# A change to a kernel

A Trainium2 kernel in raw Bass. Each change is traced through the code before it is run; then its result is given, and at the end why.

## The inputs

From the reference program:

~~~python
kernel_name = 'mk_decoder_preln_d4_seqx_r8_040d6f'
~~~

The reference program's inputs, by name, type and shape:

~~~text
x: float32 [8, 128, 128]
ctx_1024: float32 [8, 128, 128]
mask_BxS2_bf1: bool [8, 128]
L0_attn_ln_w: float32 [128]
L0_attn_ln_b: float32 [128]
L0_attn_W_in: float32 [128, 512]
L0_attn_conv_w: float32 [256, 1, 4]
L0_attn_conv_b: float32 [256]
L0_attn_W_xproj: float32 [256, 136]
L0_attn_W_dt: float32 [8, 256]
L0_attn_b_dt: float32 [256]
L0_attn_A_log: float32 [256, 64]
L0_attn_D: float32 [256]
L0_attn_W_out: float32 [256, 128]
L0_xattn_W_q: float32 [128, 128]
L0_xattn_W_kv: float32 [128, 256]
L0_xattn_W_c: float32 [128, 128]
L0_ffn_gate_weight: float32 [8, 128]
L0_ffn_w_gate: float32 [8, 64, 128]
L0_ffn_w_up: float32 [8, 64, 128]
L0_ffn_w_down: float32 [8, 128, 64]
L0_ffn_ws_gate: float32 [128, 128]
L0_ffn_ws_up: float32 [128, 128]
L0_ffn_ws_down: float32 [128, 128]
L1_attn_qkv_w: float32 [384, 128]
L1_attn_qkv_b: float32 [384]
L1_attn_proj_w: float32 [128, 128]
L1_attn_proj_b: float32 [128]
L1_attn_rel_pos_emb: float32 [255, 128]
L1_xattn_W: float32 [128, 256]
L1_xattn_b: float32 [128]
L1_ffn_Wg: float32 [128, 16]
L1_ffn_bg: float32 [16]
L1_ffn_bias: float32 [16]
L1_ffn_W1: float32 [16, 128, 256]
L1_ffn_b1: float32 [16, 256]
L1_ffn_W2: float32 [16, 256, 128]
L1_ffn_b2: float32 [16, 128]
L2_attn_wq: float32 [128, 128]
L2_attn_wk: float32 [128, 32]
L2_attn_wv: float32 [128, 32]
L2_attn_wo: float32 [128, 128]
L2_xattn_w_sim: float32 [384]
L2_xattn_b_sim: float32 [1]
L2_xattn_W_qv: float32 [512, 128]
L2_xattn_b_qv: float32 [128]
L2_ffn_ln1_w: float32 [128]
L2_ffn_ln1_b: float32 [128]
L2_ffn_ln2_w: float32 [128]
L2_ffn_ln2_b: float32 [128]
L2_ffn_Wqkv: float32 [128, 384]
L2_ffn_bqkv: float32 [384]
L2_ffn_Wo: float32 [128, 128]
L2_ffn_bo: float32 [128]
L2_ffn_gate_W: float32 [128, 8]
L2_ffn_fc1_w: float32 [8, 512, 128]
L2_ffn_fc1_b: float32 [8, 512]
L2_ffn_fc2_w: float32 [8, 128, 512]
L2_ffn_fc2_b: float32 [8, 128]
L3_attn_W_attn: float32 [128, 256]
L3_attn_b_attn: float32 [256]
L3_attn_W_k2: float32 [128, 128]
L3_attn_b_k2: float32 [128]
L3_attn_W_proj: float32 [128, 128]
L3_attn_b_proj: float32 [128]
L3_xattn_Wq: float32 [128, 128]
L3_xattn_bq: float32 [128]
L3_xattn_Wk: float32 [128, 128]
L3_xattn_bk: float32 [128]
L3_xattn_Wv: float32 [128, 128]
L3_xattn_bv: float32 [128]
L3_xattn_Wo: float32 [128, 128]
L3_xattn_bo: float32 [128]
L3_ffn_shared_up: float32 [512, 128]
L3_ffn_shared_gate: float32 [512, 128]
L3_ffn_shared_down: float32 [128, 512]
L3_ffn_routed_up: float32 [7, 512, 128]
L3_ffn_routed_gate: float32 [7, 512, 128]
L3_ffn_routed_down: float32 [7, 128, 512]
L3_ffn_router_w: float32 [7, 128]
~~~

## The kernel

This version passes the check below. Parts that the changes do not touch are left out, as marked.

~~~python
from contextlib import ExitStack
import numpy as np
import concourse.bass as bass
from concourse import mybir
F32 = mybir.dt.float32
BF16 = mybir.dt.bfloat16
U8 = mybir.dt.uint8
U32 = mybir.dt.uint32
I32 = mybir.dt.int32
ACT = mybir.ActivationFunctionType
ALU = mybir.AluOpType
AX = mybir.AxisListType
B, S, D = 8, 128, 128
T = B * S
# ... lines 15 to 17 left out
NG = H // HG
# ... lines 19 to 22 left out
IC = INNER // 128
# ... lines 24 to 306 left out
def attention_inputs(nc, m, parts, v_source=None, v_weight=None, v_bias=None, turn=None, fresh=False):
    call = m.n_proj
    slots = 2 if turn else 4
    units = [(j, half) for j in range(len(parts)) for half in range(2)]
    with ExitStack() as ctx:
        ps = [[ctx.enter_context(nc.psum_tensor(f"in_ps{call}_{i}_{k}", [128, HALF], F32))
               for k in range(2 if turn else 1)] for i in range(slots)]
        pv = ctx.enter_context(nc.psum_tensor(f"val_ps{call}", [S, B, D], F32))
        if turn:
# ... lines 316 to 325 left out
        def _(pe):
            def product(u):
# ... lines 328 to 330 left out
                for k, w in enumerate(weights[:2 if turn else 1]):
# ... lines 332 to 351 left out
        def _(dve):
            if turn:
                for u, (j, half) in enumerate(units):
# ... lines 355 to 357 left out
                    nc.vector.tensor_tensor(out, product[0], turn[0](half), ALU.mult)
                    nc.vector.tensor_tensor(swapped[u][:], product[1], turn[1](half), ALU.mult).then_inc(m.evac, 1)
# ... lines 360 to 366 left out
        def _(pool):
# ... lines 368 to 370 left out
            if turn:
# ... lines 372 to 376 left out
        def _(act):
            if not turn:
# ... lines 379 to 386 left out
def attend(nc, m, QT, KT, O, bias, beside=None):
# ... lines 388 to 390 left out
    UNITS = B * NG
    with ExitStack() as ctx:
# ... lines 393 to 414 left out
        def _(pe):
# ... lines 416 to 427 left out
            def turn(u):
# ... lines 429 to 443 left out
            def turn_back(b):
                pe.wait_ge(m.po_copied, B0 + b + 1)
                if b >= 1:
                    pe.wait_ge(m.out_done, B0 + b)
                for g in range(NG):
                    t = nc.tensor.transpose(back[:, g, :], POs[b % 2][:, g, :], ident)
                t.then_inc(m.turned_back, 1)
# ... lines 451 to 458 left out
            for u in range(0, UNITS, 2):
                turn(u)
                turn(u + 1)
                if u + 4 < UNITS:
                    add_bias(u + 4)
                    add_bias(u + 5)
                if u % NG == 2 and u >= NG:
                    turn_back(u // NG - 1)
                if u + 4 < UNITS:
# ... lines 468 to 472 left out
            weigh(UNITS - 2)
            weigh(UNITS - 1)
            turn_back(B - 1)
        @block.vector
        def _(dve):
# ... lines 478 to 495 left out
            for u in range(0, UNITS, 2):
                copy(u)
                copy(u + 1)
                for k in (u + 4, u + 5):
                    if k < UNITS:
# ... lines 501 to 505 left out
        def _(act):
# ... lines 507 to 520 left out
            for u in range(0, UNITS, 2):
# ... lines 522 to 527 left out
    Y = m.X if target is None else target
# ... lines 529 to 533 left out
        py = ctx.enter_context(nc.psum_tensor(f"tail_y{n}", [S, B, D], F32))
# ... lines 535 to 626 left out
        py = ctx.enter_context(nc.psum_tensor(f"sum_y{m.n_proj}", [S, B, D], F32))
# ... lines 628 to 766 left out
                            dve.wait_ge(x_copied, h * IC + c + 1)
                        else:
                            dve.wait_ge(steps.sem, before[c])
                        out = conv[:, c, cols[h]].rearrange("p (b s) -> p b s", b=HB)
                        tap = padded[c][:, h * HB:(h + 1) * HB, k:k + S]
                        if k == 0:
                            t = nc.vector.tensor_scalar(out, tap, conv_w[:, c, 0:1], m.w("conv_b")[:, c:c + 1],
                                                        ALU.mult, ALU.add)
                        else:
                            t = nc.vector.scalar_tensor_tensor(out=out, in0=tap, scalar=conv_w[:, c, k:k + 1],
                                                               in1=out, op0=ALU.mult, op1=ALU.add)
                        if k == TAPS - 1:
                            t.then_inc(conv_done, 1)
                        else:
                            before[c] = steps.inc(t)
            at = lambda a, h: a[:, :, cols[h]]
            for h in halves:
                dve.wait_ge(delta_copied, (h + 1) * IC)
                nc.vector.scalar_tensor_tensor(out=at(low, h), in0=at(delta, h), scalar=-1.0, in1=at(delta, h),
                                               op0=ALU.mult, op1=ALU.min).then_inc(low_ready, 1)
            for h in halves:
                dve.wait_ge(e_ready, h + 1)
                nc.vector.tensor_scalar(at(w, h), at(e, h), 1.0, None, ALU.add).then_inc(w_ready, 1)
            v = []
            for h in halves:
                dve.wait_ge(w_ready, h + 1)
                v.append(steps.inc(nc.vector.scalar_tensor_tensor(out=at(low, h), in0=at(w, h), scalar=-1.0, in1=at(e, h),
                                                                  op0=ALU.add, op1=ALU.subtract)))
            for h in halves:
                dve.wait_ge(steps.sem, v[h])
                dve.wait_ge(ln_ready, h + 1)
                v[h] = steps.inc(nc.vector.tensor_tensor(at(low, h), at(ln_w, h), at(low, h), ALU.subtract))
            for h in halves:
                dve.wait_ge(steps.sem, v[h])
                nc.vector.scalar_tensor_tensor(out=at(delta, h), in0=at(delta, h), scalar=0.0, in1=at(low, h),
                                               op0=ALU.max, op1=ALU.add).then_inc(delta_ready, 1)
                dve.wait_ge(delta_ready, h + 1)
                nc.vector.tensor_tensor(at(du, h), at(delta, h), at(u, h), ALU.mult).then_inc(du_ready, 1)
        @block.gpsimd
        def _(pool):
            for c in range(IC):
                nc.gpsimd.memset(padded[c][:, :, 0:TAPS - 1], 0.0).then_inc(pads_ready, 1)
            nc.gpsimd.tensor_tensor(m.X[:], m.X[:], m.XN[:], ALU.add)
            nc.gpsimd.memset(Cz[:], 0.0)
            pool.wait_ge(a_ready, 1)
            for c in range(IC):
                nc.gpsimd.tensor_tensor(A_pairs[:, c, :, :, :].rearrange("p i j n -> p (i j) n"),
                                        bcast_mid(A[:, c, :], 2 * QUADS), bcast_last(m.w("pair_rows"), STATE), ALU.mult)
                nc.gpsimd.tensor_scalar(D_order[:, c, :], m.w("order"), m.w("Dskip")[:, c:c + 1], None, ALU.mult)
def mamba_output(nc, m, gate, y):
    W_out = m.w("W_out").rearrange("p (c n) -> p c n", c=IC)
    with ExitStack() as ctx:
        py = ctx.enter_context(nc.psum_tensor("mamba_y", [S, B, D], F32))
        norm = Norm(nc, m, ctx, m.X, m.XN)
        early = EarlyWork(nc, m, ctx, norm.ps)
        gated = m.sem("mamba_gated")
        block = ctx.enter_context(nc.Block())
        base = m.n_proj
        m.n_proj += 2
        @block.vector
        def _(dve):
            for half in range(2):
                at = slice(half * HALF, (half + 1) * HALF)
                for c in range(IC):
                    nc.vector.tensor_tensor(y[:, c, at], y[:, c, at], gate[:, c, at], ALU.mult).then_inc(gated, 1)
        @block.tensor
        def _(pe):
            for b in range(B):
                if b % 4 == 0:
                    pe.wait_ge(gated, 2 * (b // 4 + 1))
                for c in range(IC):
                    t = nc.tensor.matmul(py[:, b, :], y[:, c, b * S:(b + 1) * S], W_out[:, c, :], start=(c == 0),
                                         stop=(c == IC - 1))
                if b % 4 == 3:
                    t.then_inc(m.proj, 1)
        early.emit(block)
        def add(dve, half):
            dve.wait_ge(m.proj, base + half + 1)
            bs = slice(4 * half, 4 * half + 4)
            return m.dve_steps.sem, m.dve_steps.inc(
# ... lines 847 to 853 stand in the diff
        h = [m.small_pack[:, 0:S * PAIRS], sb("h1", [128, S * PAIRS])[:]]
        at_token = [a.rearrange("p (x t) -> p x t", t=S) for a in h]
        flat = lambda a: a.rearrange("p b d -> p (b d)")
        ring = [flat(m.XN[:]), m.XNT[:], flat(m.O[:]), flat(m.masked_cos[:]), flat(m.masked_sin[:]),
                flat(m.pos_bias[:, 0:H // 2, :]), flat(m.pos_bias[:, H // 2:, :])]
        R = len(ring)
        ring = [a.rearrange("p (s i t) -> p s i t", s=2, i=4) for a in ring]
        Ys = [sb(f"Ys{k}", [128, 2, PAIRS]) for k in range(2)]
        decay = [ctx.enter_context(nc.psum_tensor(f"decay{k}", [128, 2, 4, S], F32)) for k in range(DEEP)]
        Y = ctx.enter_context(nc.psum_tensor("Y", [128, 4, 2, PAIRS], F32))
        YT = ctx.enter_context(nc.psum_tensor("YT", [128, 4, S], F32))
        spread_loaded = [m.sem(f"spread_loaded{k}") for k in range(R)]
        multiplied, decayed, fed, scanned, c_placed, summed, sum_copied, sum_turned, y_copied, zeroed = (
            m.sem(f"scan_{n}") for n in ("multiplied", "decayed", "fed", "scanned", "c_placed", "summed",
                                         "sum_copied", "sum_turned", "y_copied", "zeroed"))
        place = lambda k: (k // (2 * PER), k // PER % 2, k % PER // 4, k % 4)
        block = ctx.enter_context(nc.Block())
        @block.sync
        def _(sp):
            rows = m.dram["du_rows"]
            for k in range(TILES):
                b, c, side, q = place(k)
                if k % (TILES // 2) == 0:
                    sp.wait_ge(du_stored[k // (TILES // 2)], 16 * IC)
                if k >= R:
                    sp.wait_ge(scanned, k - R + 1)
                first = ((b * IC + c) * 128 + 64 * side + 8 * q) * S
                for j in range(2):
                    sp.dma_start(ring[k % R][64 * j:64 * j + 64],
                                 bass.AP(rows.tensor, rows.offset + first + 4 * j * S,
                                         [[0, 64], [32 * S, 2], [S, 4], [1, S]])).then_inc(spread_loaded[k % R], 16)
            sp.wait_ge(summed, UNITS - 1)
            sp.dma_start(m.small_pack[:], m.dram["small"]).then_inc(m.loaded_small, 16)
        @block.gpsimd
        def _(pool):
            for k in range(TILES):
                b = place(k)[0]
                pool.wait_ge(spread_loaded[k % R], 32 * (k // R + 1))
                x = ring[k % R].rearrange("p s i t -> p (s i) t")
                nc.gpsimd.tensor_tensor(x, x, bcast_mid(B2[:, b * S:(b + 1) * S], PER), ALU.mult).then_inc(fed, 1)
        @block.tensor
        def _(pe):
            def multiply(k):
                b, c, side, q = place(k)
                if k >= DEEP:
                    pe.wait_ge(scanned, k - DEEP + 1)
                else:
                    pe.wait_ge(zeroed, DEEP)
                for i in range(4):
                    for s in range(2):
                        g = 2 * side + s
                        strip = slice(32 * g, 32 * g + 32)
                        t = nc.tensor.matmul(
                            decay[k % DEEP][:, s, i, 1:S],
                            A_pairs[strip, c, 4 * q + i, :, :].rearrange("p j n -> p (j n)"),
                            delta[strip, c, b * S + 1:(b + 1) * S], start=True, stop=True)
                t.then_inc(multiplied, 1)
            def gather(n, part):
                b = n // IC
                if part == 0:
                    pe.wait_ge(scanned, (n + 1) * PER)
# ... lines 915 to 927 stand in the diff
                pe.wait_ge(sum_copied, n + 1)
                if n >= 2:
                    pe.wait_ge(y_copied, n - 1)
                for j in range(2):
                    rows = slice(64 * j, 64 * j + 64)
                    for half in range(2):
                        at = slice(64 * half, 64 * half + 64)
                        nc.tensor.matmul(YT[rows, n % 2, at], D_order[:, c, rows],
                                         u[:, c, b * S + 64 * half:b * S + 64 * half + 64], start=True, stop=False)
# ... lines 937 to 949 stand in the diff
                if b:
                    act.wait_ge(summed, IC * b)
                for j in range(2):
                    rows = slice(64 * j, 64 * j + 64)
                    first = Cz[rows, 0, j:j + 1]
                    window = bass.AP(first.tensor, first.offset, [first.ap[0], [16 * 32, 8], [34, 16]])
                    t = nc.scalar.activation(window, C2[rows, b * S:(b + 1) * S].rearrange("p (i m) -> p i m", i=8),
                                             ACT.Copy)
                t.then_inc(c_placed, 1)
            def copy_sum(n):
                act.wait_ge(summed, n + 1)
                nc.scalar.activation(Ys[n % 2][:], Y[:, n % 2, :, :], ACT.Copy).then_inc(sum_copied, 1)
            def copy_y(n):
                b, c = n // IC, n % IC
                if n == 0:
                    for stored in du_stored:
                        act.wait_ge(stored, 16 * IC)
# ... lines 967 to 983 stand in the diff
                nc.vector.memset(decay[k][:, :, :, 0:1], 0.0).then_inc(zeroed, 1)
            for k in range(TILES):
                n = k // PER
                out = h[n % 2][:, k % PER * T:(k % PER + 1) * T]
                dve.wait_ge(decayed, k + 1)
                dve.wait_ge(fed, k + 1)
                if n >= 2 and k % PER == 0:
                    dve.wait_ge(summed, n - 1)
                nc.vector.tensor_tensor_scan(out, decay[k % DEEP][:].rearrange("p s i t -> p (s i t)"),
                                             ring[k % R].rearrange("p s i t -> p (s i t)"), 0.0, ALU.mult,
                                             ALU.add).then_inc(scanned, 1)
class Route:
    def __init__(self, nc, m, ctx, E, weight, kind, comb, rows=(), onehot=None, ps=None):
        self.nc, self.m, self.E, self.weight, self.kind, self.comb, self.rows = nc, m, E, weight, kind, comb, rows
        self.onehot = onehot
        self.n = n = m.n_route
        m.n_route += 1
        self.EP = EP = 16 if E > 8 else 8
        sb = lambda name, shape, dt=F32: ctx.enter_context(nc.sbuf_tensor(f"{name}_r{n}", shape, dt))
        self.val, self.eq = sb("val", [S, B, EP]), sb("eq", [S, B, EP])
        self.best, self.index = sb("best", [S, B, 8]), sb("index", [S, B, 8], U32)
        self.indexf, self.wt, self.tmp = sb("indexf", [S, B, 2]), sb("wt", [S, B, 2]), sb("tmp", [S, B])
        self.ps = ps if ps is not None else ctx.enter_context(nc.psum_tensor(f"logits{n}", [S, B, EP], F32))
    def emit(self, block):
        nc, m, n, E, EP, kind, comb = self.nc, self.m, self.n, self.E, self.EP, self.kind, self.comb
        val, eq, best, index, indexf = self.val, self.eq, self.best, self.index, self.indexf
        wt, tmp, ps = self.wt, self.tmp, self.ps
        v = {}
        @block.vector
        def _(dve):
            steps = m.dve_steps
            dve.wait_ge(m.logits_done, n + 1)
            if kind == "sigmoid":
                dve.wait_ge(m.route_exped, n + 1)
                steps.done(dve, nc.vector.tensor_scalar(val[:], val[:], 1.0, None, ALU.add))
                steps.done(dve, nc.vector.reciprocal(val[:], val[:]))
            elif kind == "softmax_all":
                steps.done(dve, nc.vector.memset(val[:], -1.0))
                steps.done(dve, nc.vector.tensor_reduce(tmp[:], ps[:, :, 0:E], AX.X, ALU.max))
                v["shifted"] = steps.inc(nc.vector.tensor_tensor(val[:, :, 0:E], ps[:, :, 0:E], bcast_last(tmp[:], E),
                                                                 ALU.subtract))
                dve.wait_ge(m.route_exped, n + 1)
                steps.done(dve, nc.vector.tensor_reduce(tmp[:], val[:, :, 0:E], AX.X, ALU.add))
                steps.done(dve, nc.vector.reciprocal(tmp[:], tmp[:]))
                steps.done(dve, nc.vector.tensor_tensor(val[:, :, 0:E], val[:, :, 0:E], bcast_last(tmp[:], E),
                                                        ALU.mult))
            else:
                steps.done(dve, nc.vector.tensor_copy(val[:], ps[:]))
                for row in self.rows:
                    steps.done(dve, nc.vector.tensor_tensor(val[:], val[:], bcast_mid(row, B), ALU.add))
            for b in range(B):
                k = steps.inc(nc.vector.max(best[:, b, :], val[:, b, :]))
            dve.wait_ge(steps.sem, k)
            if kind == "softmax_two":
                v["second"] = steps.inc(nc.vector.tensor_tensor(tmp[:], best[:, :, 1], best[:, :, 0], ALU.subtract))
            for b in range(B):
                k = steps.inc(nc.vector.max_index(index[:, b, :], best[:, b, :], val[:, b, :]))
            dve.wait_ge(steps.sem, k)
            steps.done(dve, nc.vector.tensor_copy(indexf[:], index[:, :, 0:2]))
            if self.onehot is not None:
                for k in range(2):
                    v["onehot"] = steps.inc(nc.vector.tensor_tensor(
                        self.onehot[:].rearrange("p e (k b) -> p k b e", k=2)[:, k], bcast_mid(m.w("iota16")[:, 0:EP], B),
                        bcast_last(indexf[:, :, k], EP), ALU.is_equal))
            if kind in ("sigmoid", "softmax_all"):
                eps, times = (1e-20, 2.5) if kind == "sigmoid" else (1e-9, 1.0)
                steps.done(dve, nc.vector.scalar_tensor_tensor(out=tmp[:], in0=best[:, :, 0], scalar=eps,
                                                               in1=best[:, :, 1], op0=ALU.add, op1=ALU.add))
                steps.done(dve, nc.vector.reciprocal(tmp[:], tmp[:]))
                for k in range(2):
                    steps.done(dve, nc.vector.scalar_tensor_tensor(
                        out=wt[:, :, k], in0=best[:, :, k], scalar=times, in1=tmp[:], op0=ALU.mult, op1=ALU.mult))
            else:
                dve.wait_ge(m.route_exped, n + 1)
                steps.done(dve, nc.vector.tensor_scalar(wt[:, :, 0], tmp[:], 1.0, None, ALU.add))
                steps.done(dve, nc.vector.reciprocal(wt[:, :, 0], wt[:, :, 0]))
                steps.done(dve, nc.vector.tensor_tensor(wt[:, :, 1], wt[:, :, 0], tmp[:], ALU.mult))
            for k in range(2 if self.onehot is None else 0):
                out = comb if k == 0 else eq[:]
                steps.done(dve, nc.vector.tensor_tensor(out, bcast_mid(m.w("iota16")[:, 0:EP], B),
# ... lines 1064 to 1088 left out
def sparse_stage(nc, m, layer, routed, FC, kind, func, weights, source, rows=(), b2=None, gated=False, last=False,
                 residual=None, affine=None):
    E, EP = routed, 16 if routed > 8 else 8
# ... lines 1092 to 1105 left out
    with ExitStack() as ctx:
        sb = lambda name, shape, dt=F32: ctx.enter_context(nc.sbuf_tensor(f"{name}_s{call}", shape, dt))
        bank = lambda name: ctx.enter_context(nc.psum_tensor(f"{name}_s{call}", [128, HALF], F32))
# ... lines 1109 to 1115 left out
        W = [space[:, i * WIDTH:(i + 1) * WIDTH] for space in dead for i in range(space.shape[1] // WIDTH)]
        W += [sb(f"W{i}", [128, WIDTH])[:] for i in range(2)]
        DEEP = len(W)
# ... lines 1119 to 1124 left out
        Y = [bank(f"Y{i}") for i in range(2)]
# ... lines 1126 to 1131 left out
        else:
            comb, part, combT = sb("comb", [S, B, EP]), sb("part", [S, B, EP]), sb("combT", [EP, T])
# ... lines 1134 to 1142 left out
        w_loaded = [sem(f"w_loaded{i}_") for i in range(DEEP)]
# ... lines 1144 to 1162 left out
        def _(sp):
            def fetch(j):
                e = sp.value_load(expert_i[0:1, j:j + 1], min_val=0, max_val=E - 1)
                if j >= DEEP:
                    sp.wait_ge(downed.sem, downed.at(j - DEEP + 1))
                sp.dma_start(W[j % DEEP], weights[bass.ds(e, 1)].squeeze(0)).then_inc(w_loaded[j % DEEP].sem, w_loaded[j % DEEP].by(16))
# ... lines 1169 to 1171 left out
            for j in range(min(DEEP, NB)):
# ... lines 1173 to 1177 left out
            for j in range(DEEP, NB):
# ... lines 1179 to 1209 left out
        def _(pe):
            def turn(q):
# ... lines 1212 to 1218 left out
            def up(j):
                u = BESIDE + j
                pe.wait_ge(w_loaded[j % DEEP].sem, w_loaded[j % DEEP].at(16 * (j // DEEP + 1)))
# ... lines 1222 to 1225 left out
                for fc in range(FC):
                    at = slice(fc * 128, (fc + 1) * 128)
                    t = nc.tensor.matmul(G[u % UPS][:, at], W[j % DEEP][:, at], x, start=True, stop=True)
                for fc in range(FC if gated else 0):
                    at = slice(fc * 128, (fc + 1) * 128)
                    t = nc.tensor.matmul(U[u % UPS][:, at], W[j % DEEP][:, F + fc * 128:F + (fc + 1) * 128], x,
                                         start=True, stop=True)
                t.then_inc(up_done.sem, up_done.by(1))
            def to_down(j):
# ... lines 1235 to 1237 left out
                for fc in range(FC):
                    t = nc.tensor.matmul(Y[j % 2][:, 0:D], hid[j % HIDS][:, fc, :],
                                         W[j % DEEP][:, down + fc * 128:down + (fc + 1) * 128],
# ... lines 1241 to 1288 left out
            turn(0)
            for j in range(NB):
                up(j)
                if j % 4 == 1 and j // 4 + 1 < len(GROUPS):
                    turn(j // 4 + 1)
# ... lines 1294 to 1298 left out
        def _(act):
# ... lines 1300 to 1308 left out
            else:
# ... lines 1310 to 1313 left out
                for j in range(NB):
# ... lines 1315 to 1317 left out
                    for fc in range(FC):
                        t = nc.scalar.activation(hid[j % HIDS][:, fc, :], G[j % UPS][:, fc * 128:(fc + 1) * 128], func,
                                                 bias=W[j % DEEP][:, down + F + fc:down + F + fc + 1])
                    t.then_inc(acted.sem, acted.by(1))
        @block.vector
        def _(dve):
# ... lines 1324 to 1376 left out
            else:
                oh = onehot[:].rearrange("p e (k b) -> p k b e", k=2)
                v = steps.inc(nc.vector.tensor_tensor(comb[:], oh[:, 0], bcast_last(route.wt[:, :, 0], EP), ALU.mult))
                v = steps.inc(nc.vector.tensor_tensor(part[:], oh[:, 1], bcast_last(route.wt[:, :, 1], EP), ALU.mult))
                dve.wait_ge(steps.sem, v)
                nc.vector.tensor_tensor(comb[:], comb[:], part[:], ALU.add).then_inc(comb_ready.sem, comb_ready.by(1))
# ... lines 1383 to 1483 left out
def cross_attention0(nc, m):
    m.V = m.sb("V", [S, B, H, 32])
    m.pos_parts = [m.sb(f"pos_part{k}", [S, H, S], BF16) for k in range(3)]
    with ExitStack() as ctx:
# ... lines 1488 to 1490 left out
        attention_inputs(nc, m, [(QT, m.XNT, m.w("L0x_q"), m.w("L0x_qs")), (KT, m.CT, m.w("L0x_k"), m.w("L0x_ks"))],
                         m.CT, m.w("L0x_v"), turn=(four(m.masked_cos), four(m.masked_sin)), fresh=True)
# ... lines 1493 to 1495 left out
        def split_bias(pool, k):
# ... lines 1497 to 1500 left out
            elif k < 4:
                part = m.pos_parts[k - 1]
                m.pool_steps.done(pool, nc.gpsimd.tensor_copy(part[:], m.pos_bias[:]))
                if k < 3:
                    m.pool_steps.done(pool, nc.gpsimd.tensor_tensor(m.pos_bias[:], m.pos_bias[:], part[:],
# ... lines 1506 to 1508 left out
def attention1(nc, m):
    with ExitStack() as ctx:
# ... lines 1511 to 1514 left out
        attend(nc, m, QT, KT, m.O,
               bias=lambda g, b: [(m.flipb[:], part[:, g * HG:(g + 1) * HG, :]) for part in m.pos_parts])
# ... lines 1517 to 1524 left out
def attention2(nc, m):
    with ExitStack() as ctx:
        sb = lambda name, shape, dt=F32: ctx.enter_context(nc.sbuf_tensor(f"{name}_a2", shape, dt))
        QT, KT = sb("QT", [D, T]), sb("KT", [D, T])
        attention_inputs(nc, m, [(QT, m.XNT, m.w("L2a_q"), m.w("L2a_qs")), (KT, m.XNT, m.w("L2a_k"), m.w("L2a_ks"))],
                         m.XNT, m.w("L2a_v"),
                         turn=[lambda half, t=t: bcast_mid(m.w(t), B // 2) for t in ("rope2c", "rope2s")])
# ... lines 1532 to 1880 left out
    both = np.where((f == 0) | (f == S // 2), 1.0, 2.0)[:, None] / S
# ... lines 1882 to 1971 left out
~~~

## The check

Each version is built for the chip and then run in the instruction-level simulator with its race detector on. The run must end, and the outputs must be finite and agree with the reference within bounds. A version can fail by a data race, a semaphore race, a deadlock, NaN or inf, wrong values, a read of memory that it has not written, or a refusal by the build. The simulator fills memory that was never written with NaN and refuses most reads of bytes that still belong to an earlier tile.

## Change 1, to the kernel above

~~~diff
--- before.py
+++ after.py
@@ -847,7 +847,7 @@
                 nc.vector.tensor_tensor(m.X[:, bs, :], m.X[:, bs, :], py[:, bs, :], ALU.add))
         norm.emit(block, add)
 def scan_block(nc, m, u, delta, du, A_pairs, D_order, B2, C2, Cz, du_stored):
-    UNITS, PER, DEEP = B * IC, 8, 3
+    UNITS, PER, DEEP, PARTS = B * IC, 8, 3, 7
     TILES = UNITS * PER
     with ExitStack() as ctx:
         sb = lambda name, shape, dt=F32: ctx.enter_context(nc.sbuf_tensor(name, shape, dt))
@@ -915,13 +915,13 @@
                     pe.wait_ge(c_placed, b + 1)
                     if n >= 2:
                         pe.wait_ge(sum_copied, n - 1)
-                half = part // 2
-                for turn in range(8 * (part % 2), 8 * (part % 2) + 8):
+                for turn in range(32 * part // PARTS, 32 * (part + 1) // PARTS):
+                    half = turn // 16
                     for i in range(4):
-                        token = 64 * half + 16 * i + turn
+                        token = 64 * half + 16 * i + turn % 16
                         t = nc.tensor.matmul(Y[32 * i:32 * i + 32, n % 2, half, :], Cz[:, token, :],
-                                             at_token[n % 2][:, :, token], start=(turn == 0), stop=(turn == 15))
-                if part == 3:
+                                             at_token[n % 2][:, :, token], start=(turn % 16 == 0), stop=(turn % 16 == 15))
+                if part == PARTS - 1:
                     t.then_inc(summed, 1)
             def turn_back(n):
                 b, c = n // IC, n % IC
@@ -937,13 +937,14 @@
                         t = nc.tensor.matmul(YT[rows, n % 2, at], Ys[n % 2][:, half, :],
                                              m.w("alternate")[:, rows], start=False, stop=True)
                 t.then_inc(sum_turned, 1)
-            for k in range(TILES + 18):
+            for k in range(TILES + 21):
                 if k < TILES:
                     multiply(k)
-                if k >= 11 and (k - 11) % 8 < 4 and (k - 11) // 8 < UNITS:
-                    gather((k - 11) // 8, (k - 11) % 8)
-                if k >= 17 and (k - 17) % 8 == 0 and (k - 17) // 8 < UNITS:
-                    turn_back((k - 17) // 8)
+                n, part = (k - 11) // 8, (k - 11) % 8
+                if 0 <= n < UNITS and part < PARTS:
+                    gather(n, part)
+                if k >= 20 and (k - 20) % 8 == 0 and (k - 20) // 8 < UNITS:
+                    turn_back((k - 20) // 8)
         @block.scalar
         def _(act):
             def place_c(b):
@@ -967,17 +968,17 @@
                 act.wait_ge(sum_turned, n + 1)
                 nc.scalar.activation(du[:, c, b * S:(b + 1) * S], YT[:, n % 2, :], ACT.Copy).then_inc(y_copied, 1)
             place_c(0)
-            for k in range(TILES + 19):
+            for k in range(TILES + 22):
                 if k < TILES:
                     act.wait_ge(multiplied, k + 1)
                     x = decay[k % DEEP][:, :, :, 1:S].rearrange("p s i t -> p (s i) t")
                     nc.scalar.activation(x, x, ACT.Exp).then_inc(decayed, 1)
-                if k % 16 == 8 and 0 < k // 16 < B:
+                if k % 16 == 10 and 0 < k // 16 < B:
                     place_c(k // 16)
-                if k >= 15 and (k - 15) % 8 == 0 and (k - 15) // 8 < UNITS:
-                    copy_sum((k - 15) // 8)
                 if k >= 18 and (k - 18) % 8 == 0 and (k - 18) // 8 < UNITS:
-                    copy_y((k - 18) // 8)
+                    copy_sum((k - 18) // 8)
+                if k >= 21 and (k - 21) % 8 == 0 and (k - 21) // 8 < UNITS:
+                    copy_y((k - 21) // 8)
         @block.vector
         def _(dve):
             for k in range(DEEP):
~~~

### Trace

1. Hunks in order.
- Hunk 1: adds the constant `PARTS = 7`.
- Hunk 2: `gather` spreads its 32 turns over 7 parts; touches `Y` (PSUM), `Cz`, `at_token`, the start/stop flags, and `summed`, now incremented at part 6.
- Hunk 3: PE loop runs to `TILES + 21`; `gather(n, part)` at k = 11 + 8n + part for parts 0..6; `turn_back(n)` moves from k = 17 + 8n to 20 + 8n.
- Hunk 4: ACT loop runs to `TILES + 22`; `place_c(b)` moves from k = 16b + 8 to 16b + 10, `copy_sum(n)` from 15 + 8n to 18 + 8n, `copy_y(n)` from 18 + 8n to 21 + 8n.

2. Constants. `pe.wait_ge(gated, 2 * (b // 4 + 1))` counts IC increments per half, so IC = 2. UNITS = 16, TILES = 128, DEEP = 3. `decay[k]` is [128, 2, 4, 128] fp32, 4096 bytes, two banks each. No allocation changes.

3. Are all turns covered once? `32 * part // 7` gives 0, 4, 9, 13, 18, 22, 27, 32. Parts are 0-3, 4-8, 9-12, 13-17, 18-21, 22-26, 27-31. Turn 13 gives half 0, token 16i + 13. Turn 16 gives half 1, token 64 + 16i with start. Turn 31 gives half 1, token 64 + 16i + 15 with stop. The order of matmuls into `Y` equals the old order: half 0 turns 0..15, then half 1 turns 0..15, each i in its own quadrant. `t` at part 6 is the last matmul, and the Trainium skill, "TensorE: Matmul & The Clock Gate", states that matmuls complete in program order, so `summed` marks the whole unit.

4. Do accumulation groups interleave in a bank? For unit n the open groups run from k = 11 + 8n to 17 + 8n; unit n+1 starts at 19 + 8n. No start of another unit lands in `Y` inside an open group. The start of half 1 clears bits only after half 0 has stopped, and data stays. `multiply` writes `decay`; `turn_back` writes `YT`, separate tensors, and opens and closes its groups inside one call. The groups stay whole.

5. Loop bounds. For k < 11, `(k - 11) // 8` is negative and `0 <= n` rejects it. Last gather: n = 15, part 6 at k = 137. Last `turn_back(15)` at k = 140 < 149. Last `copy_sum(15)` at 138, `copy_y(15)` at 141 < 150. All semaphores reach the old totals.

6. Deadlock through `place_c`? PE gather(n, 0) at k = 11 + 8n waits `c_placed >= b + 1`. For b = 1, n = 2, PE k = 27. ACT runs `place_c(1)` at k = 26 after the exp of tile 26, which needs `multiplied >= 27`, issued at PE k = 26. It waits `summed >= 2`, given by gather(1, 6) at PE k = 25. Both precede the PE stall at 27. For b = 7: ACT k = 122, `summed >= 14` from gather(13, 6) at PE k = 121, needed at PE k = 123. No cycle. The same wait orders the overwrite of `Cz` after every read by units 2b-2 and 2b-1.

7. Deadlock through DVE? At tile k = 8n, n >= 2, DVE waits `summed >= n - 1`, from gather(n-2, 6) at PE k = 8n + 1. To reach it PE runs multiply(8n + 1), waiting `scanned >= 8n - 1`, tiles up to 8n - 2, which come before the DVE stall. For n = 2: multiply(17) needs `scanned >= 15`, then gather(0, 6) gives `summed` = 1, and scan 16 runs. Gather(n-2, 0) at k = 8n - 5 needs `scanned >= 8n - 8`, earlier still. The margin holds, and the wait protects `h[n % 2]` from overwrite.

8. Deadlock through `copy_sum` and `copy_y`? `copy_sum(n)` at ACT k = 18 + 8n waits `summed >= n + 1` from PE k = 17 + 8n; `turn_back(n)` at PE k = 20 + 8n waits for it. `copy_y(n)` at ACT k = 21 + 8n waits `sum_turned >= n + 1` from PE k = 20 + 8n. Each of these waits leads back to an earlier PE step, so none hangs.

9. Does ACT read `Y` while PE writes the same bank? `copy_sum(n)` reads `Y[:, n % 2, :, :]`; gather(n+1, 0) writes slot (n+1) % 2 from PE k = 19 + 8n and waits only `sum_copied >= n`, which is copy_sum(n-1). The Trainium skill, "PSUM — Partial Sum Buffer", states that two engines on one bank and quadrant collide even at different columns. Size of a slot: `out = h[...][:, k % PER * T:...]` spans 8 × 1024 = 8192 = S × PAIRS, so PAIRS = 64. A slot is 2 × 64 × 4 = 512 bytes, and `Y` is 4 × 512 = 2048 bytes, one bank. Slots 0 and 1 share it, and both accesses cover all four quadrants. An order is required.

10. The order available. The chain is: ACT issues copy_sum(n), then a later exp increments `decayed`, DVE scans, PE's `multiply` waits `scanned`. Old code: copy_sum(0) at ACT k = 15, exp(16) follows it, scan 16 gives `scanned` = 17, multiply(19) waits `scanned >= 17`, gather(1, 0) follows at k = 19. The chain closed exactly. New code: copy_sum(0) is at ACT k = 18, after exp(18). Before gather(1, 0) at k = 19, PE has waited for `scanned >= 17` in multiply(19), `scanned >= 16` in gather, and `c_placed >= 1`; n = 1 skips the `sum_copied` wait. Those reach back only to exp(16) and `place_c(0)`, both issued before copy_sum(0). In the other direction copy_sum(0) waits `summed >= 1` only, from k = 17. PE first waits on this copy in `turn_back(0)` at k = 20, after gather(1, 0) and gather(1, 1). So the ACT read of slot 0 and the PE writes of slot 1 are unordered in one bank.

11. Middle and last trips. n = 1: copy_sum(1) at ACT k = 26, after `place_c(1)`; gather(2, 0) at k = 27 waits `c_placed >= 2` and `sum_copied >= 1`, neither covering copy_sum(1). n = 14: copy_sum at k = 130, gather(15, 0) at k = 131 waits `sum_copied >= 14`, which is copy 13. The gap repeats for every unit but the last. In time, both start just after gather(n, 6) ends, so they can overlap.

12. `YT` and `Ys`. `YT` is 2048 bytes, one bank. `copy_y(0)` at ACT k = 21; `turn_back(1)` at PE k = 28 follows multiply(28), waiting `scanned >= 26`, hence exp(25), later on ACT's FIFO queue than copy_y(0). `Ys[0]` is rewritten by copy_sum(2) after `summed >= 3` at PE k = 33, which completes after turn_back(0) at k = 20. `sp.wait_ge(summed, UNITS - 1)` covers unit 14, the last reader of `h[0]`.

13. Weighing. Values, flags, bounds and totals hold, and no cycle of waits exists. The missing order in step 10 is structural and present on every schedule, first between copy_sum(0) and gather(1, 0) in the bank of `Y`. The forecast is a data race as a PSUM bank conflict.

Verdict before the run: it fails with a data race (chance of passing: 10 in 100).

### Result

The version failed with a data race.

~~~text
PsumBankConflict: PSUM bank conflict (core 0): PE WRITE(Y) and the earlier Activation READ(Y) both use PSUM bank 6, partitions 0-31, and nothing orders them: the earlier instruction is Activation instruction #49 and engine PE is only synchronized with Activation instructions through #46.
Prior Instruction I-4533 : ACT Activation wait:S[scan_summed]>=1 out=[dt.float32@Ys0_set:[[128, 128], [1, 128]]] in=[dt.float32@Y_set:[[512, 128], [1, 128]], 0, 1, 0] func=ActivationFunctionType.Copy  update:S[scan_sum_copied]++1
Current Instruction I-1398 :  PE Matmult wait:S[scan_c_placed]>=1 out=[dt.float32@Y_set+128:[[512, 32], [1, 64]]] in=[dt.float32@h1_set:[[8192, 128], [128, 64]], dt.float32@Cz_set:[[4096, 128], [1, 32]]] start_tensor_calc=True stop_tensor_calc=False tile_size=(128, 32) tile_position=(0, 0) 
~~~

## Trying a fix

Steps 9 and 10 found it: the ACT read is `copy_sum(0)` (`wait:S[scan_summed]>=1`, I-4533, #49), and the PE write (I-1398) is the first matmul of `gather(1, 0)` in `Y`'s bank 6, synchronized only through #46. `gather` must wait for the previous unit's copy; the traced layout fills all eight banks.

~~~diff
--- before.py
+++ after.py
@@ -914,6 +914,6 @@
                     pe.wait_ge(scanned, (n + 1) * PER)
                     pe.wait_ge(c_placed, b + 1)
-                    if n >= 2:
-                        pe.wait_ge(sum_copied, n - 1)
+                    if n >= 1:
+                        pe.wait_ge(sum_copied, n)
                 for turn in range(32 * part // PARTS, 32 * (part + 1) // PARTS):
                     half = turn // 16
~~~

`gather(n, 0)` at PE k = 11 + 8n now follows `copy_sum(n - 1)`, placed at ACT k = 10 + 8n. That copy needs `summed >= n` from PE k = 9 + 8n, and the exp before it needs only `multiply(10 + 8n)`, so no cycle forms, at the tail either. `turn_back(n)` waits for `copy_sum(n)`, later on ACT than `copy_y(n - 1)`, so `YT` is ordered. The remaining risk is a second hidden fault in lines left out; it looks small. Chance of passing: 92 in 100.

The patched version passed the check.

The run confirms that the patched version builds and passes with no conflict in `Y`; it was not run on a chip. The patch cures the fault: PE now waits for the copy's completion. It gives up the unsafe overlap of that copy with the next unit's first matmuls, and keeps the seven parts and the shifted steps. Issuing `turn_back(n)` before `gather(n + 1, 0)` would supply the same wait. In the forecast, "the exp before it" does not exist for n = 15, since k = 130 is past the 128 tiles.

## Why change 1 failed

The Trainium skill, "PSUM — Partial Sum Buffer", gives the rule: two engines on one bank × quadrant must be ordered, even at disjoint columns. Before the change, `turn_back(0)` at k = 17 also ran `pe.wait_ge(sum_copied, n + 1)` ahead of `gather(1, 0)`, a direct wait beside the chain through `scanned`.

A chip would be harmed whenever the two overlap: that page reports status 1004 and wrong reads (not run).

The trace in hindsight. Steps 9 and 10 decided it and hold. The last sentence of step 11 is inexact: for n = 0 neither access starts just after `gather(0, 6)`. The copy follows exp(18), and `gather(1, 0)` follows `multiply(19)`, which waits for scan 16, itself held by `summed >= 1`. The two are unordered all the same. IC = 2 and PAIRS = 64 were inferred because the definitions of `INNER` and PAIRS are left out; the message confirms PAIRS = 64 by `[1, 64]` and the row of 512. The repeat for later units in step 11 was not shown by a run, since the failing run reported the first pair.

To carry over. When a change shifts the loop offsets of a software pipeline whose alternating slots share one PSUM bank and quadrant, list the waits PE has passed before its first write to the next slot. One of them must cover the other engine's read of the previous slot, unless that read itself waits for the writes to the next slot.
